# Conditioned mixture-of-experts feed-forward with shared experts and low-rank adapters

A Trainium2 kernel in raw Bass, and a series of changes to it. Each change is traced through the code, then its result is given.

The kernel handles 4096 tokens in eight chunks of 512. `phase1`, run through `chunks`, builds the conditioned hidden state, router weights and shared-expert sums; a loop over `steps` then runs eight routed experts, each over all eight chunks. The tensor engine multiplies into eight PSUM banks, the scalar engine applies Silu, Relu and Exp and makes high halves of split operands, the vector engine and gpsimd make products, sums and low halves, and the sync queue loads weights and stores results. Many operands lie in two arenas, `RA` and `FA`, whose columns serve different buffers at start-up, in `phase1` and in the routed loop. Order between engines comes from counted semaphores, and so does most order between dependent instructions of one engine.

## The inputs

The reference program's inputs, by name, type and shape:

~~~text
x: float32 [128, 32, 256]
cond_1024: float32 [128, 128]
L0_cond_W3: float32 [128, 256]
L0_cond_b3: float32 [256]
L0_cond_W2: float32 [256, 256]
L0_cond_b2: float32 [256]
L0_ffn_gate_weight: float32 [64, 256]
L0_ffn_inv_mapping: int32 [8, 8]
L0_ffn_mask_up_W: float32 [8, 256, 8]
L0_ffn_gate_W: float32 [8, 176, 256]
L0_ffn_gate_qa: float32 [8, 8, 8, 256]
L0_ffn_gate_qb: float32 [8, 8, 176, 8]
L0_ffn_gate_scale: float32 [8, 176]
L0_ffn_up_W: float32 [8, 176, 256]
L0_ffn_up_qa: float32 [8, 8, 8, 256]
L0_ffn_up_qb: float32 [8, 8, 176, 8]
L0_ffn_up_scale: float32 [8, 176]
L0_ffn_down_W: float32 [8, 256, 176]
L0_ffn_down_qa: float32 [8, 8, 8, 176]
L0_ffn_down_qb: float32 [8, 8, 256, 8]
L0_ffn_down_scale: float32 [8, 256]
L0_ffn_sh_gate_W: float32 [352, 256]
L0_ffn_sh_up_W: float32 [352, 256]
L0_ffn_sh_down_W: float32 [256, 352]
~~~

## The kernel

This version passes the check below. Parts that the changes do not touch are left out, as marked.

~~~python
from contextlib import ExitStack, nullcontext
import concourse.bass as bass
from concourse import mybir
F32 = mybir.dt.float32
F32R = mybir.dt.float32r
I32 = mybir.dt.int32
ALU = mybir.AluOpType
ACT = mybir.ActivationFunctionType
AX = mybir.AxisListType.X
P = 128
BATCH, SEQ, H, COND = 128, 32, 256, 128
TOKENS = BATCH * SEQ
CH = 512
NCH = TOKENS // CH
CB = CH // SEQ
TT = CH // P
KH = H // P
E, F, K, R, TOPK = 64, 8, 8, 8, 6
KR = K * R
I = 176
TAIL = I - P
CW = KR + TAIL
ISH = 2 * I
SB = [(0, ISH - 2 * P), (ISH - 2 * P, P), (ISH - P, P)]
ROUTER = slice(P - E // 2, P)
assert SB[0][1] == ROUTER.start
XA, XGA, XC, XUB, XW = 0, P, 2 * P, 2 * P + CW, 3 * P + CW
QB = KH * XW
QGA, QGC, QUC, QUB = QB, QB + P, QB + P + CW, QB + P + 2 * CW
QW = 2 * P + 2 * CW
DN = QB + QW
SPLIT = DN + 2 * H
PIECES = NCH - 2
PW = -(-SPLIT // (2 * PIECES)) * 2
SPLITW = PW * PIECES
ADR = SPLITW
MU = ADR + 2 * KR
RAWW = MU + KH * P
SGW = 3 * 2 * P
BW2, BSG, BSD = 0, KH * H, KH * H + KH * SGW
BOOT = BSD + 3 * H
CONSTS = P + 3
NEG = -1.0e9
GONE = -3.0e38
ABSENT = 3.0e38
class Unit:
    def __init__(self, e, c, k, p, w):
        self.e, self.c, self.k, self.p, self.w = e, c, k, p, w
        self.now, self.last, self.same = k + 1, k + p, k
def steps(eng):
    def unit(i, t, j=0):
        return Unit(i * 2 + t // NCH, j * 2 + t % NCH, i * NCH + (j + t // 2), t % 2, (t // NCH) % 2)
    yield None, unit(0, 0), unit(0, 1), (0, None), None
    pairs = F // 2
    with eng.Fori(0, pairs) as i:
        for t0 in (0, NCH):
            with eng.Fori(0, (NCH - 2) // 2) as j:
                for t in (t0 + 1, t0 + 2):
                    yield unit(i, t - 1, j), unit(i, t, j), unit(i, t + 1, j), (t, j), i < pairs - 1
            for t in (t0 + NCH - 1, t0 + NCH):
                yield unit(i, t - 1), unit(i, t), unit(i, t + 1), (t, None), i < pairs - 1
def build(nc, xT, condT, W3, vecs, consts, inv, boot, raw_d, scale_d, outT):
    soft_d = nc.dram_tensor("soft_scratch", (NCH * (E + F), CH), F32, kind="Internal").ap()
    packed_d = nc.dram_tensor("packed_scratch", (NCH * 3 * E, CH), F32, kind="Internal").ap()
    with ExitStack() as ctx:
        def sb(name, cols, dt=F32):
            return ctx.enter_context(nc.sbuf_tensor(name, [P, cols], dt))
        def carve(arena, sizes):
            out, at = [], 0
            for n in sizes:
                out.append(arena[:, at:at + n])
                at += n
            assert at <= arena.shape[1], (at, arena.shape)
            return out
# ... lines 75 to 81 left out
        scb = sb("scales", QW + H)
        q = sb("q_emb", KH * BATCH)[:, :].rearrange("p (k b) -> p k b", k=KH)
        cst = sb("consts", CONSTS)
        eye, lomask, rowno = cst[:, 0:P], cst[:, P:P + 1], cst[:, P + 1:P + 3]
        onehot = sb("onehot", 2 * E)
        vec = sb("vectors", 2 * KH)
        unused = sb("unused", KH)
        b3s, b2s = vec[:, 0:KH], vec[:, KH:2 * KH]
        tail2 = sb("tail_hi_lo", CH, F32R)
        RA = sb("arena_r", 16 * CH + 2 * SPLITW, F32R)
        FA = sb("arena_f", 13 * CH)
        used = 2 * KH * CH + CH + 5 * TT * E + TT * (E + F) + TT * E + 2 * CH + TT * 8 + 2 * TT + 2 * TT * F + KH * CB
        LEFT = 13 * CH - used - CH
# ... lines 95 to 105 left out
        xc = xc_.rearrange("p (k t) -> p k t", k=KH)
        hf = hf_.rearrange("p (k t) -> p k t", k=KH)
        lg, ex, rep, wsel, z, st, top = (v.rearrange("p (j e) -> p j e", j=TT)
                                         for v in (lg, ex, rep, wsel, z, st, top))
        W3s, cTs, invs = sS[:, 0:H], sS[:, H:H + BATCH], z[:, 0, :].bitcast(I32)
        invf, invn = ex[:, 0, :], ex[:, 1, :]
        SDraw = FA[:, used:used + 3 * H]
        r2 = carve(RA, [CH] * 16 + [2 * SPLITW])
        Vg, Vu, Xg, Xu, Ahi, Alo, Rhi, Rlo = (r2[2 * n:2 * n + 2] for n in range(8))
        Wt = [W_even[:, :].rearrange("p (s m) -> p s m", s=2), r2[16].rearrange("p (s m) -> p s m", s=2)]
        f2 = carve(FA, [CH] * 13)
        wexp, wdn, scl = (f2[2 * n:2 * n + 2] for n in range(3))
        ap, sA, sC, mA, mC, adc, adp = f2[6:13]
        PS = ctx.enter_context(nc.psum_tensor("ps", [P, 8, CH], F32))
        pC, pA, pB, pG, pad, pa = (PS[:, n, :] for n in range(6))
        pY = PS[:, 6:8, :]
        APK = slice(P - 32, P - 32 + 3 * K)
        TAILS = slice(KR, CW)
        def sem(name):
            return ctx.enter_context(nc.semaphore(name))
        def sems(names):
            return [sem(n) for n in names.split()]
        def pairs(names):
            return [[sem(n + "_even"), sem(n + "_odd")] for n in names.split()]
        (q_in, consts_in, x_in, w2_in, sg_in, sd_in, raw_in, soft_out, y_out) = sems(
            "q_in consts_in x_in w2_in sg_in sd_in raw_in soft_out y_out")
        (inv_f, inv_n, inv_w, inv_c, onehot_ok, q_mm, q_ok, boot_hi, w2_lo, boot_lo, xc_hi0, h_hi0, hf0_ok) = sems(
            "inv_f inv_n inv_w inv_c onehot_ok q_mm q_ok boot_hi w2_lo boot_lo xc_hi0 h_hi0 hf0_ok")
        (vsum_ok, xsum_ok, xc0_ok, xc_ok, xc_hi, xc_lo, h_mm, hf_ok, h_hi, h_lo, rl_zero, rl_cp, tl_mm, lg_ok) = sems(
            "vsum_ok xsum_ok xc0_ok xc_ok xc_hi xc_lo h_mm hf_ok h_hi h_lo rl_zero rl_cp tl_mm lg_ok")
        (top_ok, absent_ok, rep_ok, dl_ok, ex_ok, sm_ok, rs_ok, wsel_ok, wn_ok, wT_mm, wT_cp, fl_mm) = sems(
            "top_ok absent_ok rep_ok dl_ok ex_ok sm_ok rs_ok wsel_ok wn_ok wT_mm wT_cp fl_mm")
        (z_neg, z_all, tot_ok, gm_ok, z_sub, z_exp, gs_ok, gr_ok, soft_ok, sT_mm, sT_cp, s_hi, s_lo) = sems(
            "z_neg z_all tot_ok gm_ok z_sub z_exp gs_ok gr_ok soft_ok sT_mm sT_cp s_hi s_lo")
# ... lines 140 to 148 left out
        def f32(v):
            return v.bitcast(F32)
        def when(eng, t, steps_, cond):
            return eng.If(cond) if t in steps_ else nullcontext()
        def real(e):
            if isinstance(e, int):
                return e
            return nc.s_assert_within(e, 0, F - 1, skip_runtime_bounds_check_because="left out in the last pair")
        def chunks(eng, body):
            body(0, True, False)
            with eng.Fori(1, NCH - 1) as c:
                body(c, False, False)
            body(NCH - 1, False, True)
        block = ctx.enter_context(nc.Block())
        @block.sync
        def _(sp):
            sp.dma_start(y[:, :, 0:CH], xT[:, :, 0:CH]).then_inc(x_in, 16)
            sp.dma_start(W3s, W3).then_inc(q_in, 16)
            sp.dma_start(raw[:, BW2:BSG], boot[:, BW2:BSG]).then_inc(w2_in, 16)
            sp.dma_start(raw[:, BSG:BSD], boot[:, BSG:BSD]).then_inc(sg_in, 16)
            sp.dma_start(SDraw, boot[:, BSD:BOOT]).then_inc(sd_in, 16)
            with sp.Fori(1, NCH) as c:
                sp.wait_ge(x_in, c * 16)
                sp.dma_start(y[:, :, bass.ds(c * CH, CH)], xT[:, :, bass.ds(c * CH, CH)]).then_inc(x_in, 16)
            def load_split(e):
                e = real(e)
                sp.dma_start(raw[:, 0:SPLITW], raw_d[bass.ds(e * P, P), 0:SPLITW]).then_inc(raw_in, 16)
            def load_rest(e):
                e = real(e)
                sp.dma_start(raw[:, ADR:RAWW], raw_d[bass.ds(e * P, P), ADR:RAWW]).then_inc(raw_in, 16)
                row = scale_d[bass.ds(e, 1), :]
                sp.dma_start(scb[:, :], bass.AP(row.tensor, row.offset, [[0, P], [1, QW + H]])).then_inc(raw_in, 16)
            sp.wait_ge(boot_hi, 3)
            sp.wait_ge(w2_lo, 1)
            sp.wait_ge(boot_lo, 2)
            load_split(0)
            load_rest(0)
            def store(c):
                sp.wait_ge(sT_cp, c + 1)
                sp.dma_start(soft_d[bass.ds(c * (E + F), E + F), :], sTs[0:E + F, :]).then_inc(soft_out, 16)
                sp.wait_ge(s_hi, c + 1)
                sp.dma_start(packed_d[bass.ds(c * 3 * E, E), :], f32(sfs[0:E, 0, :])).then_inc(soft_out, 16)
                sp.dma_start(packed_d[bass.ds(c * 3 * E + 2 * E, E), :], f32(sfs[0:E, 0, :])).then_inc(soft_out, 16)
                sp.wait_ge(s_lo, c + 1)
                sp.dma_start(packed_d[bass.ds(c * 3 * E + E, E), :], f32(sfs[0:E, 1, :])).then_inc(soft_out, 16)
            def next_split(e):
                sp.wait_ge(piece_hi, e * PIECES)
                sp.wait_ge(piece_lo, e * PIECES)
                sp.wait_ge(g_mm, e)
                load_split(e)
            def next_rest(e):
                sp.wait_ge(adw_hi, e)
                sp.wait_ge(adw_lo, e)
                load_rest(e)
# ... lines 203 to 227 left out
            for prev, cur, nxt, (t, _j), more in steps(sp):
                if prev is None:
                    sp.wait_ge(soft_out, 64 * (NCH - 2))
                    sp.wait_ge(sg_mm, 3 * NCH)
                    sp.wait_ge(wn_ok, NCH)
                    sp.wait_ge(zeros_ok, 2)
                    load_unit(cur)
                    load_unit(nxt)
# ... lines 236 to 255 left out
        def _(pe):
            def product(out, parts, first=True, last=True):
                for n, (lhsT, rhs) in enumerate(parts):
                    mm = pe.matmul(out, lhsT, rhs, start=first and n == 0, stop=last and n == len(parts) - 1)
                return mm
            def three(w_hi, w_lo, v_hi, v_lo):
                return [(w_hi, v_hi), (w_lo, v_hi), (w_hi, v_lo)]
            pe.wait_ge(q_in, 16 * 3)
            for m in range(KH):
                mm = product(PS[:, 2, m * BATCH:(m + 1) * BATCH], [(W3s[:, m * P:(m + 1) * P], cTs)])
            mm.then_inc(q_mm, 1)
            def h_products(c):
                pe.wait_ge(xc_hi, c + 1)
                pe.wait_ge(xc_lo, c + 1)
                pe.wait_ge(hf_ok, c)
                for m in range(KH):
                    ms = slice(m * P, (m + 1) * P)
                    product(PS[:, m, :], [x for k in range(KH) for x in
                                               three(W2s[:, 0, k, ms], W2s[:, 1, k, ms], xcs[:, 0, k, :], xcs[:, 1, k, :])]).then_inc(h_mm, 1)
            def h_of(c):
                return [[hs[:, s, k, bass.ds(c * CH, CH)] for k in range(KH)] for s in (0, 1)]
            pe.wait_ge(boot_hi, 1)
            pe.wait_ge(w2_lo, 1)
            h_products(0)
            pe.wait_ge(consts_in, 16 * 2)
            pe.wait_ge(onehot_ok, 1)
            pe.wait_ge(boot_hi, 3)
            pe.wait_ge(boot_lo, 2)
            def shared_up(c, b):
                hh, hl = h_of(c)
# ... lines 286 to 288 left out
                for g in (0, 1):
                    ms = slice((2 * b + g) * P, (2 * b + g + 1) * P)
                    mm = product(PS[:, 4 + g, :], [x for k in range(KH) for x in
                                                     three(SGs[:, 0, k, ms], SGs[:, 1, k, ms], hh[k], hl[k])])
                mm.then_inc(sg_mm, 1)
            def shared_down(c, b):
                n = SB[b][1]
# ... lines 296 to 299 left out
                for m in range(KH):
                    ms = slice(m * P, (m + 1) * P)
                    mm = product(PS[:, 6 + m, :], three(SDs[0:n, 0, b, ms], SDs[0:n, 1, b, ms],
                                                        hSs[0:n, b, 0, :], hSs[0:n, b, 1, :]),
                                 first=b == 0, last=b == 2)
                mm.then_inc(sy_mm, 1)
            def gather(c):
                pe.wait_ge(wT_cp, c + 1)
                for j in range(TT // 2):
                    mm = product(PS[:, 3, (TT // 2 + j) * P:(TT // 2 + j + 1) * P],
                                 [(wTs[:, j * P:(j + 1) * P], onehot[:, :])])
                mm.then_inc(fl_mm, 1)
            def groups_to_rows(c):
                pe.wait_ge(soft_ok, c + 1)
                pe.wait_ge(tot_ok, c + 1)
                pe.wait_ge(sT_cp, c)
                for j in range(TT):
                    mm = pe.transpose(PS[0:E + F, 2, j * P:(j + 1) * P], st[:, j, :], eye)
                mm.then_inc(sT_mm, 1)
            def g_products(e, bank):
                pe.wait_ge(raw_in, e * 48 + 48)
                pe.wait_ge(a3_ok, e)
                pe.wait_ge(g3g_ok, e)
                pe.wait_ge(g3u_ok, e)
                product(bank[:, 0:XW], [(raw[:, MU + k * P:MU + (k + 1) * P], raw[:, k * XW:(k + 1) * XW])
                                        for k in range(KH)]).then_inc(g_mm, 1)
            def phase1(c, first, last):
                pe.wait_ge(h_hi, c + 1)
                pe.wait_ge(h_lo, c + 1)
                shared_up(c, 0)
                if not first:
                    gather(c - 1)
                    shared_down(c - 1, 2)
                pe.wait_ge(rl_cp, c + 1)
                pe.wait_ge(tot_ok, c)
                pe.wait_ge(z_all, c)
                for j in range(TT):
                    mm = pe.transpose(PS[:, 3, j * P:(j + 1) * P], RLs[:, j * P:(j + 1) * P], eye)
                mm.then_inc(tl_mm, 1)
                shared_up(c, 1)
                if last:
                    pe.wait_ge(hf_ok, NCH)
                    g_products(0, pA)
                else:
                    h_products(c + 1)
                shared_up(c, 2)
                shared_down(c, 0)
                if not first and not last:
                    groups_to_rows(c - 1)
                shared_down(c, 1)
                if last:
                    groups_to_rows(c - 1)
                pe.wait_ge(wn_ok, c + 1)
                pe.wait_ge(lg_ok, c + 1)
                for j in range(TT // 2):
                    mm = pe.transpose(PS[:, 3, j * P:(j + 1) * P], wsel[:, 2 * j:2 * j + 2, :], eye)
                mm.then_inc(wT_mm, 1)
            chunks(pe, phase1)
            def w(n, s, at, width=P, rows=slice(0, P)):
                return Wt[n.w][rows, s, at:at + width]
            def from_h(n, at, width=P):
                hh, hl = h_of(n.c)
                return [x for k in range(KH) for x in
                        three(w(n, 0, k * XW + at, width), w(n, 1, k * XW + at, width), hh[k], hl[k])]
# ... lines 364 to 372 left out
            def down_adapter(n, fresh):
# ... lines 374 to 381 left out
                product(pad, [(ADt[0:CW, n.w, 1, :], tail2[0:CW, :]),
                              (ADt[:, n.w, 0, :], Ahi[n.p]), (ADt[:, n.w, 0, :], Alo[n.p])]).then_inc(ad_mm[n.p], 1)
            def gate_up(n, fresh, starting=False):
                packed = slice(0, KR + 3 * K)
                if fresh:
                    pe.wait_ge(g3g_ok, n.e + 1)
                    pe.wait_ge(g3u_ok, n.e + 1)
                pe.wait_ge(mulC[1 - n.p], n.last)
                product(pC[0:CW, :], from_h(n, XC, CW), last=False)
                pe.wait_ge(vg_hi[n.p], n.now)
# ... lines 392 to 398 left out
                product(pC[0:CW, :], [
                    (w(n, 0, QGC, CW), Vg[n.p]), (w(n, 1, QGC, CW, packed), Xg[n.p][packed, :]),
                    (w(n, 0, QUC, CW), Vu[n.p]), (w(n, 1, QUC, CW, up), Xu[n.p][up, :])],
                    first=False).then_inc(gC_mm[n.p], 1)
                if starting:
                    groups_to_rows(NCH - 1)
# ... lines 405 to 412 left out
            def down(n):
# ... lines 414 to 418 left out
                pe.wait_ge(loC[n.p], n.now)
                pe.wait_ge(ad_hi[n.p], n.now)
                pe.wait_ge(ad_lo[n.p], n.now)
                r = slice(0, CW)
                for m in range(KH):
                    dR = DN + H + m * P
                    mm = product(pY[:, m, :], three(w(n, 0, dR, P, r), w(n, 1, dR, P, r), Rhi[n.p][r, :], Rlo[n.p][r, :]),
                                 first=False)
                mm.then_inc(y_mm[n.p], 1)
            for prev, cur, nxt, (t, _j), more in steps(pe):
                if prev is None:
                    pe.wait_ge(s_mul, 3 * NCH)
                    adapters_in(cur, True)
                    gather(NCH - 1)
# ... lines 433 to 446 left out
                    with pe.If(more):
                        g_products(cur.e + 1, pG)
        @block.scalar
        def _(act):
            def copy(out, in_):
                return act.activation(out, in_, ACT.Copy)
            def load_silu():
                act.activation(unused[:, :], b2s, ACT.Silu)
            act.dma_start(cTs, condT).then_inc(q_in, 16)
            act.dma_start(vec[:, :], vecs).then_inc(q_in, 16)
            act.dma_start(cst[:, :], consts).then_inc(consts_in, 16)
            act.dma_start(invs, bass.AP(inv.tensor, 0, [[0, P], [1, E]])).then_inc(consts_in, 16)
            act.wait_ge(w2_in, 16)
            copy(W2s[:, 0].rearrange("p k m -> p (k m)"), raw[:, BW2:BSG]).then_inc(boot_hi, 1)
            def condition_high(c):
                act.wait_ge(xc0_ok, c + 1)
                act.wait_ge(xc_ok, c + 1)
                act.wait_ge(h_mm, c * KH)
                copy(xcs[:, 0], xc).then_inc(xc_hi, 1)
            def h_high(c):
                act.wait_ge(h_hi, c)
                act.wait_ge(h_lo, c)
                for m in range(KH):
                    act.wait_ge(h_mm, c * KH + m + 1)
                    last = act.activation(hf[:, m, :], PS[:, m, :], ACT.Relu, bias=b2s[:, m:m + 1])
                last.then_inc(hf_ok, 1)
                act.wait_ge(hf_ok, c + 1)
                copy(hs[:, 0, :, bass.ds(c * CH, CH)], hf).then_inc(h_hi, 1)
            act.wait_ge(xc0_ok, 1)
            copy(xcs[:, 0, 0], xc[:, 0]).then_inc(xc_hi0, 1)
            act.wait_ge(xc_ok, 1)
            copy(xcs[:, 0, 1], xc[:, 1]).then_inc(xc_hi, 1)
            act.wait_ge(sg_in, 16)
            copy(SGs[:, 0].rearrange("p k m -> p (k m)"), raw[:, BSG:BSD]).then_inc(boot_hi, 1)
            act.wait_ge(sd_in, 16)
            copy(SDs[:, 0].rearrange("p b m -> p (b m)"), SDraw).then_inc(boot_hi, 1)
            for m in range(KH):
                act.wait_ge(h_mm, m + 1)
                act.activation(hf[:, m, :], PS[:, m, :], ACT.Relu, bias=b2s[:, m:m + 1]
                               ).then_inc((hf0_ok, hf_ok)[m], 1)
                act.wait_ge((hf0_ok, hf_ok)[m], 1)
                copy(hs[:, 0, m, 0:CH], hf[:, m, :]).then_inc((h_hi0, h_hi)[m], 1)
            load_silu()
            act.wait_ge(boot_hi, 3)
            act.wait_ge(boot_lo, 2)
            def shared_silu(c, b):
                n = SB[b][1]
                act.wait_ge(sg_mm, c * 3 + b + 1)
                act.wait_ge(s_mul, c * 3 + b)
                act.activation(sS[0:n, :], PS[0:n, 4, :], ACT.Silu).then_inc(s_sil, 1)
            def shared_high(c, b, first):
                n = SB[b][1]
                act.wait_ge(s_mul, c * 3 + b + 1)
                if not first:
                    act.wait_ge(sy_mm, c * 3 + b - 2)
                copy(hSs[0:n, b, 0, :], mS[0:n, :]).then_inc(s_ahi, 1)
            def routed_rows(c):
                act.wait_ge(wT_mm, c + 1)
                act.wait_ge(fl_mm, c)
                copy(wTs, PS[:, 3, 0:TT * E]).then_inc(wT_cp, 1)
            def groups_exp(c):
                act.wait_ge(z_sub, c + 1)
                act.activation(z, z, ACT.Exp).then_inc(z_exp, 1)
            def group_rows(c):
                act.wait_ge(sT_mm, c + 1)
                act.wait_ge(soft_out, c * 64)
                act.wait_ge(s_lo, c)
                copy(sTs[0:E + F, :], PS[0:E + F, 2, :]).then_inc(sT_cp, 1)
            def group_rows_high(c):
                act.wait_ge(sT_cp, c + 1)
                copy(sfs[0:E, 0, :], sTs[0:E, :]).then_inc(s_hi, 1)
# ... lines 518 to 520 left out
                act.wait_ge(g3g_ok, e)
                act.wait_ge(g3u_ok, e)
                copy(Gh[:, :], bank[:, 0:XW]).then_inc(g_hi, 1)
            def phase1(c, first, last):
                if not first:
                    routed_rows(c - 1)
                shared_silu(c, 0)
                act.wait_ge(tl_mm, c)
                act.wait_ge(rl_zero, 1)
                copy(RLs[0:E // 2, :], PS[ROUTER, 4, :])
                copy(RLs[E // 2:E, :], PS[ROUTER, 5, :]).then_inc(rl_cp, 1)
                if not last:
                    condition_high(c + 1)
                shared_high(c, 0, first)
                shared_silu(c, 1)
                if last:
                    g_high(0, pA)
                act.wait_ge(dl_ok, c + 1)
                act.activation(ex, ex, ACT.Exp).then_inc(ex_ok, 1)
                if not first:
                    groups_exp(c - 1)
                shared_high(c, 1, first)
                if not last:
                    h_high(c + 1)
                shared_silu(c, 2)
                if not first:
                    group_rows(c - 1)
                shared_high(c, 2, first)
                if not first:
                    group_rows_high(c - 1)
            chunks(act, phase1)
            routed_rows(NCH - 1)
            def adapters_high(n):
                g, u = slice(0, KR), slice(KR, P)
                act.wait_ge(ap_ok[n.p], n.now)
                act.wait_ge(gB_mm[n.p], n.same)
                copy(Vg[n.p][g, :], ap[g, :]).then_inc(vg_hi[n.p], 1)
                copy(Vu[n.p][u, :], ap[u, :]).then_inc(vu_hi[n.p], 1)
            def adapters_high_again(n):
                g, u = slice(0, KR), slice(KR, P)
                copy(Xg[n.p][g, :], ap[g, :]).then_inc(xg_hi[n.p], 1)
                copy(Xu[n.p][u, :], ap[u, :]).then_inc(xu_hi[n.p], 1)
            def tail_silu(n):
                act.wait_ge(gC_mm[n.p], n.now)
                act.wait_ge(mulC[1 - n.p], n.last)
                act.activation(sC[TAILS, :], pC[0:TAIL, :], ACT.Silu).then_inc(silC[n.p], 1)
            for prev, cur, nxt, (t, _j), more in steps(act):
                if prev is None:
                    act.wait_ge(sg_mm, 3 * NCH)
                    adapters_high(cur)
                    groups_exp(NCH - 1)
                    adapters_high_again(cur)
                    load_silu()
                    act.wait_ge(zeros_ok, 4)
                    tail_silu(cur)
                    group_rows(NCH - 1)
                    group_rows_high(NCH - 1)
                    adapters_high(nxt)
                else:
                    act.wait_ge(ad_mm[prev.p], prev.now)
                    act.wait_ge(ad_sum[1 - prev.p], prev.last)
                    copy(adc[0:KR, :], pad[KR:P, :]).then_inc(ad_cp[prev.p], 1)
                    with when(act, t, (15, 16), more):
                        adapters_high(nxt)
                    act.wait_ge(adp_ok[prev.p], prev.now)
                    act.wait_ge(y_mm[prev.p], prev.same)
                    copy(Rhi[prev.p][0:KR, :], adp[0:KR, :]).then_inc(ad_hi[prev.p], 1)
                    with when(act, t, (16,), more):
                        tail_silu(cur)
                with when(act, t, (15, 16), more):
                    adapters_high_again(nxt)
                with when(act, t, (16,), more):
                    act.wait_ge(gA_mm[cur.p], cur.now)
                    act.wait_ge(mulA[1 - cur.p], cur.last)
                    act.activation(sA, pA, ACT.Silu).then_inc(silA[cur.p], 1)
                    act.wait_ge(mulC[cur.p], cur.now)
                    act.wait_ge(y_mm[cur.p], cur.same)
                    copy(Rhi[cur.p][TAILS, :], mC[TAILS, :]).then_inc(hiC[cur.p], 1)
                    act.wait_ge(ad_mm[1 - cur.p], cur.last)
                    copy(tail2[0:TAIL, :], mC[TAILS, :]).then_inc(thiC[cur.p], 1)
                    act.wait_ge(mulA[cur.p], cur.now)
                    copy(Ahi[cur.p], mA).then_inc(hiA[cur.p], 1)
                    act.wait_ge(loC[cur.p], cur.now)
                    copy(tail2[TAILS, :], f32(Rlo[cur.p][TAILS, :])).then_inc(tloC[cur.p], 1)
                if prev is None:
                    g_high(1)
# ... lines 607 to 610 left out
        def _(dve):
            sub = ALU.subtract
            def condition_sums(c):
                xs = y[:, :, bass.ds(c * CH, CH)].rearrange("p k (b s) -> p k b s", s=SEQ)
                dve.wait_ge(x_in, c * 16 + 16)
                dve.wait_ge(xsum_ok, c)
                dve.tensor_reduce(vs.rearrange("p (k b) -> p k b", k=KH), xs, AX, ALU.add).then_inc(vsum_ok, 1)
            def condition_xsum(c):
                xs = y[:, :, bass.ds(c * CH, CH)].rearrange("p k (b s) -> p k b s", s=SEQ)
                dve.wait_ge(vsum_ok, c + 1)
                dve.wait_ge(xc_hi, c)
                dve.wait_ge(xc_lo, c)
                for k in reversed(range(KH)):
                    last = dve.scalar_tensor_tensor(
                        xc[:, k, :].rearrange("p (b s) -> p b s", s=SEQ), xs[:, k], float(SEQ),
                        vs[:, k * CB:(k + 1) * CB].unsqueeze(2).broadcast_to([P, CB, SEQ]), ALU.mult, ALU.add)
                last.then_inc(xsum_ok, 1)
            def condition_q(c, k, ok):
                dve.wait_ge(xsum_ok, c + 1)
                dve.wait_ge(q_ok, 1)
                v = xc[:, k, :].rearrange("p (b s) -> p b s", s=SEQ)
                qc = q[:, k, bass.ds(c * CB, CB)].unsqueeze(2).broadcast_to([P, CB, SEQ])
                dve.tensor_tensor(v, v, qc, ALU.mult).then_inc(ok, 1)
            condition_sums(0)
            condition_xsum(0)
            dve.wait_ge(q_in, 16 * 3)
            dve.wait_ge(q_mm, 1)
            for m in range(KH):
                last = dve.tensor_scalar(q[:, m, :], PS[:, 2, m * BATCH:(m + 1) * BATCH], b3s[:, m:m + 1], 0.0,
                                         ALU.add, ALU.max)
            last.then_inc(q_ok, 1)
            condition_q(0, 0, xc0_ok)
            condition_q(0, 1, xc_ok)
            dve.wait_ge(boot_hi, 1)
            dve.tensor_tensor(W2s[:, 1].rearrange("p k m -> p (k m)"), raw[:, BW2:BSG],
                              f32(W2s[:, 0].rearrange("p k m -> p (k m)")), sub).then_inc(w2_lo, 1)
            dve.wait_ge(xc_hi0, 1)
            dve.tensor_tensor(xcs[:, 1, 0], xc[:, 0], f32(xcs[:, 0, 0]), sub)
            dve.wait_ge(xc_hi, 1)
            dve.tensor_tensor(xcs[:, 1, 1], xc[:, 1], f32(xcs[:, 0, 1]), sub).then_inc(xc_lo, 1)
            dve.wait_ge(consts_in, 16 * 2)
            dve.tensor_copy(invf, invs).then_inc(inv_f, 1)
            dve.wait_ge(inv_f, 1)
            dve.tensor_scalar(invn, invf, 0.0, float(E), ALU.is_lt, ALU.mult).then_inc(inv_n, 1)
            dve.wait_ge(inv_n, 1)
            dve.tensor_tensor(invf, invf, invn, ALU.add).then_inc(inv_w, 1)
            dve.wait_ge(inv_w, 1)
            dve.tensor_scalar(invf, invf, 0.0, float(E - 1), ALU.max, ALU.min).then_inc(inv_c, 1)
            dve.wait_ge(inv_c, 1)
            for n in (0, 1):
                last = dve.tensor_scalar(onehot[:, n * E:(n + 1) * E], invf, rowno[:, n:n + 1], None, ALU.is_equal)
            last.then_inc(onehot_ok, 1)
            dve.wait_ge(h_hi0, 1)
            dve.tensor_tensor(hs[:, 1, 0, 0:CH], hf[:, 0], f32(hs[:, 0, 0, 0:CH]), sub)
            dve.wait_ge(h_hi, 1)
            dve.tensor_tensor(hs[:, 1, 1, 0:CH], hf[:, 1], f32(hs[:, 0, 1, 0:CH]), sub).then_inc(h_lo, 1)
            def shared_mul(c, b):
                n = SB[b][1]
                dve.wait_ge(s_sil, c * 3 + b + 1)
                dve.wait_ge(s_ahi, c * 3 + b)
                dve.wait_ge(s_alo, c * 3 + b)
                dve.tensor_tensor(mS[0:n, :], PS[0:n, 5, :], sS[0:n, :], ALU.mult).then_inc(s_mul, 1)
            def by_group(v):
                return v.rearrange("p j (f k) -> p (j f) k", k=K)
            def groups_masked(c):
# ... lines 676 to 682 left out
                dve.wait_ge(z_neg, c + 1)
                dve.tensor_tensor(z, z, flat, ALU.add).then_inc(z_all, 1)
            def groups_less_max(c):
                dve.wait_ge(z_all, c + 1)
                dve.tensor_reduce(gm, by_group(z), AX, ALU.max).then_inc(gm_ok, 1)
                dve.wait_ge(gm_ok, c + 1)
                dve.tensor_tensor(by_group(z), by_group(z), gm.unsqueeze(2).broadcast_to([P, TT * F, K]), sub
                                  ).then_inc(z_sub, 1)
            def groups_normalised(c):
                dve.wait_ge(z_exp, c + 1)
                dve.tensor_reduce(gs, by_group(z), AX, ALU.add).then_inc(gs_ok, 1)
                dve.wait_ge(gs_ok, c + 1)
                dve.reciprocal(gs, gs).then_inc(gr_ok, 1)
# ... lines 696 to 700 left out
            def shared_add(c):
                yc = y[:, :, bass.ds(c * CH, CH)]
                dve.wait_ge(sy_mm, c * 3 + 3)
                dve.tensor_tensor(yc, yc, pY, ALU.add).then_inc(sy_add, 1)
            def g_rows(rows, e, out, cols, ok, bank):
                dve.wait_ge(g_hi, e + 1)
                dve.scalar_tensor_tensor(out[rows, :], f32(Gh[rows, cols]), lomask[rows, :], bank[rows, cols],
                                         ALU.mult, ALU.add).then_inc(ok, 1)
            low, high = slice(0, 3 * K), slice(KR, KR + 3 * K)
            def g_adapters(e, wp, bank=pG):
                g_rows(APK, e, A3[:, wp, :], slice(XA, XA + P), a3_ok, bank)
            def g_gate_up(e, wp, bank=pG):
                dve.wait_ge(piece_lo, e * PIECES + PIECES)
                g_rows(high, e, Wt[wp][:, 1, QGA:QGA + P + CW], slice(XGA, XGA + P + CW), g3g_ok, bank)
                g_rows(low, e, Wt[wp][:, 1, QUB:QUB + P], slice(XUB, XUB + P), g3u_ok, bank)
            def phase1(c, first, last):
                if not last:
                    condition_sums(c + 1)
                if not first:
                    shared_mul(c - 1, 2)
                if not last:
                    condition_xsum(c + 1)
                    condition_q(c + 1, 0, xc0_ok)
                if not first:
                    groups_masked(c - 1)
                shared_mul(c, 0)
                dve.wait_ge(tl_mm, c + 1)
                dve.wait_ge(dl_ok, c)
                dve.wait_ge(rep_ok, c)
                dve.tensor_copy(lg, PS[:, 3, :].rearrange("p (j s) -> p j s", j=TT)[:, :, 0:E]).then_inc(lg_ok, 1)
                dve.wait_ge(lg_ok, c + 1)
                if not first:
                    groups_less_max(c - 1)
                for j in range(TT):
                    mx = dve.max(top[:, j, :], lg[:, j, :])
                mx.then_inc(top_ok, 1)
                dve.wait_ge(top_ok, c + 1)
                dve.memset(top[:, :, TOPK:8], ABSENT).then_inc(absent_ok, 1)
                dve.wait_ge(absent_ok, c + 1)
                dve.wait_ge(ex_ok, c)
                dve.wait_ge(wsel_ok, c)
                dve.tensor_tensor(ex, lg, top[:, :, 0:1].broadcast_to([P, TT, E]), sub).then_inc(dl_ok, 1)
                for j in range(TT):
                    mr = dve.match_replace(rep[:, j, :], top[:, j, :], lg[:, j, :], GONE)
                mr.then_inc(rep_ok, 1)
                shared_mul(c, 1)
                if not first:
                    shared_add(c - 1)
                dve.wait_ge(ex_ok, c + 1)
                dve.tensor_reduce(sm, ex, AX, ALU.add).then_inc(sm_ok, 1)
                dve.wait_ge(sm_ok, c + 1)
                dve.reciprocal(rs, sm).then_inc(rs_ok, 1)
                dve.wait_ge(rep_ok, c + 1)
                dve.wait_ge(wT_mm, c)
                dve.scalar_tensor_tensor(wsel, rep, GONE / 2, ex, ALU.is_le, ALU.mult).then_inc(wsel_ok, 1)
                dve.wait_ge(wsel_ok, c + 1)
                dve.wait_ge(rs_ok, c + 1)
                dve.tensor_tensor(wsel, wsel, rs.unsqueeze(2).broadcast_to([P, TT, E]), ALU.mult).then_inc(wn_ok, 1)
                if not first:
                    groups_normalised(c - 1)
                if last:
                    shared_mul(c, 2)
                    g_adapters(0, 0, pA)
                    g_gate_up(0, 0, pA)
# ... lines 765 to 787 left out
            for prev, cur, nxt, (t, _j), more in steps(dve):
# ... lines 789 to 799 left out
                if prev is not None:
# ... lines 801 to 803 left out
                    dve.wait_ge(ad_lo[1 - n.p], n.last)
                    dve.tensor_tensor(adp[0:KR, :], pad[0:KR, :], adc[0:KR, :], ALU.add).then_inc(ad_sum[n.p], 1)
                    dve.wait_ge(ad_sum[n.p], n.now)
                    dve.wait_ge(wdn_in[n.p], n.same * 16 + 16)
# ... lines 808 to 818 left out
                if prev is None:
                    dve.wait_ge(zeros_ok, 4)
                with when(dve, t, (16,), more):
                    n = cur
# ... lines 823 to 825 left out
                    dve.wait_ge(loC[1 - n.p], n.last)
                    dve.tensor_tensor(mC[TAILS, :], pC[TAILS, :], sC[TAILS, :], ALU.mult).then_inc(mulC[n.p], 1)
                    dve.wait_ge(hiC[n.p], n.now)
                    dve.wait_ge(y_mm[n.p], n.same)
# ... lines 830 to 836 left out
                    dve.wait_ge(hiA[n.p], n.now)
                    dve.tensor_tensor(Alo[n.p], mA, f32(Ahi[n.p]), sub).then_inc(loA[n.p], 1)
                if prev is not None:
                    add_y(prev)
# ... lines 841 to 843 left out
                if t in (8, 16):
                    with dve.If(more):
                        g_adapters(cur.e + 1, 1 - cur.w)
        @block.gpsimd
        def _(pool):
            sub = ALU.subtract
            pool.memset(RLs, 0.0).then_inc(rl_zero, 1)
            def condition(c):
                pool.wait_ge(q_ok, 1)
                pool.wait_ge(xsum_ok, c + 1)
                v = xc[:, 1, :].rearrange("p (b s) -> p b s", s=SEQ)
                qc = q[:, 1, bass.ds(c * CB, CB)].unsqueeze(2).broadcast_to([P, CB, SEQ])
                pool.tensor_tensor(v, v, qc, ALU.mult).then_inc(xc_ok, 1)
                pool.wait_ge(xc_hi, c + 1)
                pool.tensor_tensor(xcs[:, 1], xc, f32(xcs[:, 0]), sub).then_inc(xc_lo, 1)
            def h_low(c):
                pool.wait_ge(h_hi, c + 1)
                cols = bass.ds(c * CH, CH)
                pool.tensor_tensor(hs[:, 1, :, cols], hf, f32(hs[:, 0, :, cols]), sub).then_inc(h_lo, 1)
            def fold(e):
                pool.wait_ge(raw_in, e * 48 + 48)
                pool.tensor_tensor(raw[:, QB:QB + QW], raw[:, QB:QB + QW], scb[:, 0:QW], ALU.mult).then_inc(foldQ, 1)
                r = raw[0:KR, DN + H:DN + 2 * H]
                pool.tensor_tensor(r, r, scb[0:KR, QW:QW + H], ALU.mult).then_inc(foldR, 1)
            def piece(e, wp, z, before):
                cols = bass.ds(z * PW, PW)
                pool.wait_ge(foldQ, e + 1)
                pool.wait_ge(foldR, e + 1)
                if before is not None:
                    pool.wait_ge(y_mm[1], before)
                pool.tensor_copy(Wt[wp][:, 0, cols], raw[:, cols]).then_inc(piece_hi, 1)
                pool.wait_ge(piece_hi, e * PIECES + z + 1)
                pool.tensor_tensor(Wt[wp][:, 1, cols], raw[:, cols], f32(Wt[wp][:, 0, cols]), sub).then_inc(piece_lo, 1)
            def adapter_weights(e, wp):
                src = raw[:, ADR:MU].rearrange("p (k m) -> p k m", k=2)
                pool.tensor_copy(ADt[:, wp, :, 0:KR], src).then_inc(adw_hi, 1)
                pool.wait_ge(adw_hi, e + 1)
                pool.tensor_tensor(ADt[:, wp, :, KR:P], src, f32(ADt[:, wp, :, 0:KR]), sub).then_inc(adw_lo, 1)
            pool.wait_ge(boot_hi, 2)
            pool.tensor_tensor(SGs[:, 1].rearrange("p k m -> p (k m)"), raw[:, BSG:BSD],
                               f32(SGs[:, 0].rearrange("p k m -> p (k m)")), sub).then_inc(boot_lo, 1)
            pool.wait_ge(boot_hi, 3)
            pool.tensor_tensor(SDs[:, 1].rearrange("p b m -> p (b m)"), SDraw,
                               f32(SDs[:, 0].rearrange("p b m -> p (b m)")), sub).then_inc(boot_lo, 1)
            def shared_low(c, b):
                n = SB[b][1]
                pool.wait_ge(s_ahi, c * 3 + b + 1)
                pool.tensor_tensor(hSs[0:n, b, 1, :], mS[0:n, :], f32(hSs[0:n, b, 0, :]), sub).then_inc(s_alo, 1)
            def group_rows_low(c):
                pool.wait_ge(s_hi, c + 1)
                pool.wait_ge(soft_out, c * 64)
                pool.tensor_tensor(sfs[0:E, 1, :], sTs[0:E, :], f32(sfs[0:E, 0, :]), sub).then_inc(s_lo, 1)
            def phase1(c, first, last):
                if last:
                    adapter_weights(0, 0)
                else:
                    condition(c + 1)
                shared_low(c, 0)
                if not first and not last:
                    piece(0, 0, c - 1, None)
                shared_low(c, 1)
                if not last:
                    h_low(c + 1)
                else:
                    pool.wait_ge(sg_mm, 3 * NCH)
                    for p in (0, 1):
                        pool.memset(f32(Xu[p][0:KR, :]), 0.0).then_inc(zeros_ok, 1)
                shared_low(c, 2)
                if first:
                    fold(0)
                else:
                    group_rows_low(c - 1)
            chunks(pool, phase1)
            pool.memset(f32(tail2[:, :]), 0.0).then_inc(zeros_ok, 1)
            pool.wait_ge(sT_mm, NCH)
            pool.wait_ge(fl_mm, NCH)
            pool.memset(sC, 0.0).then_inc(zeros_ok, 1)
            pool.wait_ge(zeros_ok, 4)
            for prev, cur, nxt, (t, j), more in steps(pool):
                with when(pool, t, (16,), more):
                    pool.wait_ge(scl_in[cur.p], cur.same * 16 + 16)
                    pool.wait_ge(silC[cur.p], cur.now)
                    pool.tensor_tensor(sC, sC, scl[cur.p], ALU.mult).then_inc(scC[cur.p], 1)
                    if prev is None:
                        group_rows_low(NCH - 1)
# ... lines 929 to 944 left out
def kernel(x, cond_1024, L0_cond_W3, L0_cond_b3, L0_cond_W2, L0_cond_b2, L0_ffn_gate_weight, L0_ffn_inv_mapping,
# ... lines 946 to 952 left out
    def tiles(a):
        return a.reshape(-1, P, a.shape[-1]).transpose(1, 0, 2)
    def T(a):
        return np.swapaxes(np.asarray(a), -1, -2)
    def rk(a):
        return np.asarray(a).transpose(0, 3, 1, 2).reshape(F, KR, a.shape[2])
# ... lines 959 to 1023 left out
    args = [nc.dram_tensor(n, a.shape, mybir.dt.from_np(a.dtype), kind="ExternalInput").ap() for n, a in arrays.items()]
    out = nc.dram_tensor("out_T", (P, KH, TOKENS), F32, kind="ExternalOutput").ap()
# ... lines 1026 to 1029 left out
~~~

## The check

Each version is built for the chip and then run in the instruction-level simulator with its race detector on. The run must end, and the outputs must be finite and agree with the reference within bounds. A version can fail by a data race (a PSUM bank conflict among them), a semaphore race, a deadlock, NaN or inf, wrong values, a read of memory that it has not written, or a refusal by the build. The simulator fills memory that was never written with NaN and refuses most reads of bytes that still belong to an earlier tile.

## Change 1, to the kernel above

~~~diff
--- before.py
+++ after.py
@@ -173,11 +173,10 @@
             def load_split(e):
                 e = real(e)
                 sp.dma_start(raw[:, 0:SPLITW], raw_d[bass.ds(e * P, P), 0:SPLITW]).then_inc(raw_in, 16)
-            def load_rest(e):
-                e = real(e)
-                sp.dma_start(raw[:, ADR:RAWW], raw_d[bass.ds(e * P, P), ADR:RAWW]).then_inc(raw_in, 16)
                 row = scale_d[bass.ds(e, 1), :]
                 sp.dma_start(scb[:, :], bass.AP(row.tensor, row.offset, [[0, P], [1, QW + H]])).then_inc(raw_in, 16)
+            def load_rest(e):
+                sp.dma_start(raw[:, ADR:RAWW], raw_d[bass.ds(real(e) * P, P), ADR:RAWW]).then_inc(raw_in, 16)
             sp.wait_ge(boot_hi, 3)
             sp.wait_ge(w2_lo, 1)
             sp.wait_ge(boot_lo, 2)
@@ -486,9 +485,6 @@
                                ).then_inc((hf0_ok, hf_ok)[m], 1)
                 act.wait_ge((hf0_ok, hf_ok)[m], 1)
                 copy(hs[:, 0, m, 0:CH], hf[:, m, :]).then_inc((h_hi0, h_hi)[m], 1)
-            load_silu()
-            act.wait_ge(boot_hi, 3)
-            act.wait_ge(boot_lo, 2)
             def shared_silu(c, b):
                 n = SB[b][1]
                 act.wait_ge(sg_mm, c * 3 + b + 1)
@@ -570,7 +566,6 @@
                     adapters_high(cur)
                     groups_exp(NCH - 1)
                     adapters_high_again(cur)
-                    load_silu()
                     act.wait_ge(zeros_ok, 4)
                     tail_silu(cur)
                     group_rows(NCH - 1)
~~~

The change moves the `scb` load from `load_rest` into `load_split`, and takes out both `load_silu()` calls together with the scalar engine's waits on `boot_hi` and `boot_lo` before `chunks`. Two things are to be checked: whether every read of `scb` by `fold` ends before the next `load_split` overwrites it, and whether the scalar engine's first `shared_silu` still follows all boot reads of the bytes it writes.

`fold(e)` reads `scb` in two instructions, one raising `foldQ` and one raising `foldR`. Every `piece` of expert e waits for both at `e + 1` before it copies, and an expert has PIECES = 6 pieces. `next_split(e)` waits for `piece_hi` and `piece_lo` at 6e, so both folds of expert e − 1 have ended before `load_split(e)` rewrites `scb`. `raw_in` still gains 3 × 16 = 48 per expert, the step that `fold` and `g_products` count in.

`sS` also holds `W3s` and `cTs`, read by the `q` matmuls. `shared_silu(0, 0)` waits for `sg_mm` at 1, raised by the last matmul of the first `shared_up`. Ahead of it the tensor engine waits for `boot_hi` at 3, `w2_lo` at 1 and `boot_lo` at 2, so the copies and subtractions from `raw` and `SDraw` have ended. The `q` matmuls come earlier there, and the Trainium skill's page "TensorE: Matmul & The Clock Gate" says matmuls complete in program order.

The deleted waits were thus already implied by `sg_mm`; the deleted Silus wrote only `unused` and raised no semaphore.

Verdict: it passes the check.

Result: the version passed the check.

## Change 2, to the kernel above

~~~diff
--- before.py
+++ after.py
@@ -456,6 +456,11 @@
             act.dma_start(vec[:, :], vecs).then_inc(q_in, 16)
             act.dma_start(cst[:, :], consts).then_inc(consts_in, 16)
             act.dma_start(invs, bass.AP(inv.tensor, 0, [[0, P], [1, E]])).then_inc(consts_in, 16)
+            act.wait_ge(q_in, 16 * 3)
+            act.wait_ge(q_mm, 1)
+            for m in range(KH):
+                last = act.activation(q[:, m, :], PS[:, 2, m * BATCH:(m + 1) * BATCH], ACT.Relu, bias=b3s[:, m:m + 1])
+            last.then_inc(q_ok, 1)
             act.wait_ge(w2_in, 16)
             copy(W2s[:, 0].rearrange("p k m -> p (k m)"), raw[:, BW2:BSG]).then_inc(boot_hi, 1)
             def condition_high(c):
@@ -633,17 +638,7 @@
                 dve.tensor_tensor(v, v, qc, ALU.mult).then_inc(ok, 1)
             condition_sums(0)
             condition_xsum(0)
-            dve.wait_ge(q_in, 16 * 3)
-            dve.wait_ge(q_mm, 1)
-            for m in range(KH):
-                last = dve.tensor_scalar(q[:, m, :], PS[:, 2, m * BATCH:(m + 1) * BATCH], b3s[:, m:m + 1], 0.0,
-                                         ALU.add, ALU.max)
-            last.then_inc(q_ok, 1)
             condition_q(0, 0, xc0_ok)
-            condition_q(0, 1, xc_ok)
-            dve.wait_ge(boot_hi, 1)
-            dve.tensor_tensor(W2s[:, 1].rearrange("p k m -> p (k m)"), raw[:, BW2:BSG],
-                              f32(W2s[:, 0].rearrange("p k m -> p (k m)")), sub).then_inc(w2_lo, 1)
             dve.wait_ge(xc_hi0, 1)
             dve.tensor_tensor(xcs[:, 1, 0], xc[:, 0], f32(xcs[:, 0, 0]), sub)
             dve.wait_ge(xc_hi, 1)
@@ -848,12 +843,13 @@
         def _(pool):
             sub = ALU.subtract
             pool.memset(RLs, 0.0).then_inc(rl_zero, 1)
-            def condition(c):
+            def condition_q(c):
                 pool.wait_ge(q_ok, 1)
                 pool.wait_ge(xsum_ok, c + 1)
                 v = xc[:, 1, :].rearrange("p (b s) -> p b s", s=SEQ)
                 qc = q[:, 1, bass.ds(c * CB, CB)].unsqueeze(2).broadcast_to([P, CB, SEQ])
                 pool.tensor_tensor(v, v, qc, ALU.mult).then_inc(xc_ok, 1)
+            def condition_low(c):
                 pool.wait_ge(xc_hi, c + 1)
                 pool.tensor_tensor(xcs[:, 1], xc, f32(xcs[:, 0]), sub).then_inc(xc_lo, 1)
             def h_low(c):
@@ -879,6 +875,10 @@
                 pool.tensor_copy(ADt[:, wp, :, 0:KR], src).then_inc(adw_hi, 1)
                 pool.wait_ge(adw_hi, e + 1)
                 pool.tensor_tensor(ADt[:, wp, :, KR:P], src, f32(ADt[:, wp, :, 0:KR]), sub).then_inc(adw_lo, 1)
+            condition_q(0)
+            pool.wait_ge(boot_hi, 1)
+            pool.tensor_tensor(W2s[:, 1].rearrange("p k m -> p (k m)"), raw[:, BW2:BSG],
+                               f32(W2s[:, 0].rearrange("p k m -> p (k m)")), sub).then_inc(w2_lo, 1)
             pool.wait_ge(boot_hi, 2)
             pool.tensor_tensor(SGs[:, 1].rearrange("p k m -> p (k m)"), raw[:, BSG:BSD],
                                f32(SGs[:, 0].rearrange("p k m -> p (k m)")), sub).then_inc(boot_lo, 1)
@@ -897,7 +897,8 @@
                 if last:
                     adapter_weights(0, 0)
                 else:
-                    condition(c + 1)
+                    condition_q(c + 1)
+                    condition_low(c + 1)
                 shared_low(c, 0)
                 if not first and not last:
                     piece(0, 0, c - 1, None)
~~~

The change moves the computation of `q` to the scalar engine, and moves the first chunk's second `xc` product and the low half of `W2s` to gpsimd. Two things are to be checked: whether each half of `xc` is multiplied by `q` exactly once per chunk before it is split, and whether the new order of waits on `q_ok`, `xsum_ok`, `boot_hi` and `w2_lo` lets every engine proceed.

For chunk 0 the vector engine runs `condition_q(0, 0, xc0_ok)` on `xc[:, 0]`, and gpsimd runs its own `condition_q(0)` on `xc[:, 1]`, raising `xc_ok`; the vector engine's `condition_q(0, 1, xc_ok)` is gone. The scalar engine splits half 0 after `xc0_ok` at 1 and half 1 after `xc_ok` at 1. For chunks 1 to 7, `phase1` has one call per half, and `condition_high` waits for both counts at `c + 1`. Each half is multiplied eight times over eight chunks, always before its split.

The tensor engine raises `q_mm` after waiting only for `q_in` at 48. The scalar engine then writes `q`, raises `q_ok`, and reaches `boot_hi` 1 after `w2_in`. The vector engine raises `xsum_ok` from `x_in` alone, so both `condition_q` calls proceed and free the scalar engine's waits for `xc0_ok` and `xc_ok`. Gpsimd next needs `boot_hi` at 1, which the scalar engine raises before it waits for either `xc` count, and gives `w2_lo`; `boot_hi` 2 and 3 follow from `sg_in` and `sd_in`. Each wait is met by an earlier event of this chain.

Verdict: it passes the check.

Result: the version passed the check.

## Change 3, on top of change 2

~~~diff
--- before.py
+++ after.py
@@ -85,7 +85,7 @@
         eye, lomask, rowno = cst[:, 0:P], cst[:, P:P + 1], cst[:, P + 1:P + 3]
         onehot = sb("onehot", 2 * E)
         vec = sb("vectors", 2 * KH)
-        unused = sb("unused", KH)
+        seed = sb("table_seed", 2)
         b3s, b2s = vec[:, 0:KH], vec[:, KH:2 * KH]
         tail2 = sb("tail_hi_lo", CH, F32R)
         RA = sb("arena_r", 16 * CH + 2 * SPLITW, F32R)
@@ -129,8 +129,9 @@
             return [[sem(n + "_even"), sem(n + "_odd")] for n in names.split()]
         (q_in, consts_in, x_in, w2_in, sg_in, sd_in, raw_in, soft_out, y_out) = sems(
             "q_in consts_in x_in w2_in sg_in sd_in raw_in soft_out y_out")
-        (inv_f, inv_n, inv_w, inv_c, onehot_ok, q_mm, q_ok, boot_hi, w2_lo, boot_lo, xc_hi0, h_hi0, hf0_ok) = sems(
-            "inv_f inv_n inv_w inv_c onehot_ok q_mm q_ok boot_hi w2_lo boot_lo xc_hi0 h_hi0 hf0_ok")
+        (inv_f, inv_n, inv_w, inv_c, onehot_ok, q_mm, q_ok) = sems("inv_f inv_n inv_w inv_c onehot_ok q_mm q_ok")
+        (seed_ok, boot_hi, w2_lo, boot_lo, xc_hi0, hf0_ok, h_hi0) = sems(
+            "seed_ok boot_hi w2_lo boot_lo xc_hi0 hf0_ok h_hi0")
         (vsum_ok, xsum_ok, xc0_ok, xc_ok, xc_hi, xc_lo, h_mm, hf_ok, h_hi, h_lo, rl_zero, rl_cp, tl_mm, lg_ok) = sems(
             "vsum_ok xsum_ok xc0_ok xc_ok xc_hi xc_lo h_mm hf_ok h_hi h_lo rl_zero rl_cp tl_mm lg_ok")
         (top_ok, absent_ok, rep_ok, dl_ok, ex_ok, sm_ok, rs_ok, wsel_ok, wn_ok, wT_mm, wT_cp, fl_mm) = sems(
@@ -167,9 +168,11 @@
             sp.dma_start(raw[:, BW2:BSG], boot[:, BW2:BSG]).then_inc(w2_in, 16)
             sp.dma_start(raw[:, BSG:BSD], boot[:, BSG:BSD]).then_inc(sg_in, 16)
             sp.dma_start(SDraw, boot[:, BSD:BOOT]).then_inc(sd_in, 16)
-            with sp.Fori(1, NCH) as c:
+            def load_x(c):
                 sp.wait_ge(x_in, c * 16)
                 sp.dma_start(y[:, :, bass.ds(c * CH, CH)], xT[:, :, bass.ds(c * CH, CH)]).then_inc(x_in, 16)
+            load_x(1)
+            load_x(2)
             def load_split(e):
                 e = real(e)
                 sp.dma_start(raw[:, 0:SPLITW], raw_d[bass.ds(e * P, P), 0:SPLITW]).then_inc(raw_in, 16)
@@ -183,6 +186,8 @@
             sp.wait_ge(boot_lo, 2)
             load_split(0)
             load_rest(0)
+            with sp.Fori(3, NCH) as c:
+                load_x(c)
             def store(c):
                 sp.wait_ge(sT_cp, c + 1)
                 sp.dma_start(soft_d[bass.ds(c * (E + F), E + F), :], sTs[0:E + F, :]).then_inc(soft_out, 16)
@@ -270,8 +275,9 @@
                 pe.wait_ge(hf_ok, c)
                 for m in range(KH):
                     ms = slice(m * P, (m + 1) * P)
-                    product(PS[:, m, :], [x for k in range(KH) for x in
-                                               three(W2s[:, 0, k, ms], W2s[:, 1, k, ms], xcs[:, 0, k, :], xcs[:, 1, k, :])]).then_inc(h_mm, 1)
+                    parts = [x for k in range(KH) for x in
+                             three(W2s[:, 0, k, ms], W2s[:, 1, k, ms], xcs[:, 0, k, :], xcs[:, 1, k, :])]
+                    product(PS[:, m, :], parts).then_inc(h_mm, 1)
             def h_of(c):
                 return [[hs[:, s, k, bass.ds(c * CH, CH)] for k in range(KH)] for s in (0, 1)]
             pe.wait_ge(boot_hi, 1)
@@ -451,11 +457,13 @@
             def copy(out, in_):
                 return act.activation(out, in_, ACT.Copy)
             def load_silu():
-                act.activation(unused[:, :], b2s, ACT.Silu)
+                act.wait_ge(seed_ok, 1)
+                act.activation(seed[:, 1:2], seed[:, 0:1], ACT.Silu)
             act.dma_start(cTs, condT).then_inc(q_in, 16)
             act.dma_start(vec[:, :], vecs).then_inc(q_in, 16)
             act.dma_start(cst[:, :], consts).then_inc(consts_in, 16)
             act.dma_start(invs, bass.AP(inv.tensor, 0, [[0, P], [1, E]])).then_inc(consts_in, 16)
+            load_silu()
             act.wait_ge(q_in, 16 * 3)
             act.wait_ge(q_mm, 1)
             for m in range(KH):
@@ -491,7 +499,6 @@
                                ).then_inc((hf0_ok, hf_ok)[m], 1)
                 act.wait_ge((hf0_ok, hf_ok)[m], 1)
                 copy(hs[:, 0, m, 0:CH], hf[:, m, :]).then_inc((h_hi0, h_hi)[m], 1)
-            load_silu()
             act.wait_ge(boot_hi, 3)
             act.wait_ge(boot_lo, 2)
             def shared_silu(c, b):
@@ -842,6 +849,7 @@
         @block.gpsimd
         def _(pool):
             sub = ALU.subtract
+            pool.memset(seed[:, 0:1], 0.0).then_inc(seed_ok, 1)
             pool.memset(RLs, 0.0).then_inc(rl_zero, 1)
             def condition_q(c):
                 pool.wait_ge(q_ok, 1)
~~~

The change feeds `load_silu` from a new `seed` buffer zeroed by gpsimd, calls it earlier, and issues the `xT` loads from the fourth chunk onward after the first expert's loads. Two things are to be checked: whether `seed[:, 0:1]` is written before every Silu that reads it, and whether `boot_hi`, `w2_lo` and `boot_lo` reach their awaited values without those later loads.

`pool.memset(seed[:, 0:1], 0.0)` is the first gpsimd instruction; it waits for nothing and raises `seed_ok` to 1. `load_silu` begins with `act.wait_ge(seed_ok, 1)`, and it is called twice: after the scalar engine's four DMA issues, and in the first routed step. Both calls read only `seed[:, 0:1]` and write `seed[:, 1:2]`, so each reads a zero already stored.

The sync queue issues chunks 0, 1 and 2 of `xT`, then waits for `boot_hi` at 3, `w2_lo` at 1 and `boot_lo` at 2. The scalar engine's path to `boot_hi` 3 needs `seed_ok`, `q_in`, `q_mm`, `w2_in`, `xc0_ok` at 1, `xc_ok` at 1, `sg_in` and `sd_in`. The two `xc` counts belong to chunk 0 and rest on `condition_sums(0)`, which needs `x_in` at 16. Gpsimd needs `boot_hi` at 1, 2 and 3 for `w2_lo` and both `boot_lo` increments. No chunk after the first enters.

`load_x(3)` then waits for `x_in` at 48, which the first three loads supply, and `condition_sums(3)` waits for 64 only in `phase1(2)`.

Verdict: it passes the check.

Result: the version passed the check.

## Change 4, on top of change 2

~~~diff
--- before.py
+++ after.py
@@ -262,8 +262,7 @@
                 return [(w_hi, v_hi), (w_lo, v_hi), (w_hi, v_lo)]
             pe.wait_ge(q_in, 16 * 3)
             for m in range(KH):
-                mm = product(PS[:, 2, m * BATCH:(m + 1) * BATCH], [(W3s[:, m * P:(m + 1) * P], cTs)])
-            mm.then_inc(q_mm, 1)
+                product(PS[:, 2, m * BATCH:(m + 1) * BATCH], [(W3s[:, m * P:(m + 1) * P], cTs)]).then_inc(q_mm, 1)
             def h_products(c):
                 pe.wait_ge(xc_hi, c + 1)
                 pe.wait_ge(xc_lo, c + 1)
@@ -457,8 +456,8 @@
             act.dma_start(cst[:, :], consts).then_inc(consts_in, 16)
             act.dma_start(invs, bass.AP(inv.tensor, 0, [[0, P], [1, E]])).then_inc(consts_in, 16)
             act.wait_ge(q_in, 16 * 3)
-            act.wait_ge(q_mm, 1)
             for m in range(KH):
+                act.wait_ge(q_mm, m + 1)
                 last = act.activation(q[:, m, :], PS[:, 2, m * BATCH:(m + 1) * BATCH], ACT.Relu, bias=b3s[:, m:m + 1])
             last.then_inc(q_ok, 1)
             act.wait_ge(w2_in, 16)
~~~

The change increments `q_mm` after each of the two `q` matmuls, and has the scalar engine wait for `m + 1` before each Relu. Two things are to be checked: whether the scalar engine's read of `PS[:, 2, 0:BATCH]` is kept apart from the second matmul's write to the same bank, and whether `q_ok` still rises only after both halves of `q` are written.

A bank of `PS` holds CH = 512 fp32 values, 2048 bytes, so `PS[:, 2, 0:128]` and `PS[:, 2, 128:256]` lie in one bank on the same 128 partitions. The first matmul now raises `q_mm` to 1, and the second follows with no wait in between. The scalar engine's first Relu waits for `q_mm` at 1, not 2. It may thus read columns 0 to 127 while the second matmul writes columns 128 to 255.

The Trainium skill's PSUM page says that two engines may not access one bank and quadrant at once, even at disjoint columns, and that the hardware does not arbitrate. In the version it starts from, `q_mm` rose once, after the second matmul, so neither Relu could meet a write.

`q_ok` is attached to `last`, the Relu with m = 1, which waits for `q_mm` at 2; the same page calls the scalar engine's queue strict FIFO, so the first Relu is ahead of it. That place holds, but it orders later readers of `q`. The first Relu and the second matmul remain unordered in bank 2.

Verdict: it fails with a data race.

Result: the version failed with a data race.

~~~text
PsumBankConflict: PSUM bank conflict (core 0): Activation READ(ps) and the earlier PE WRITE(ps) both use PSUM bank 2, partitions 0-31, and nothing orders them: the earlier instruction is PE instruction #2 and engine Activation is only synchronized with PE instructions through #1. Two engines may not access one 2048-byte PSUM bank within the same 32-partition quadrant at the same time, reads included and whether or not their bytes overlap (here partitions 0-127 on PE and 0-127 on Activation): the bank is one single-ported RAM per partition and the hardware does not arbitrate. On trn2 the NEFF runs to completion and NRT reports TRAINIUM_NC_ERROR_TYPE_PSUM_COLLISION (NRT_EXEC_COMPLETED_WITH_ERR, code 1004), a colliding read can return corrupted data and a colliding Activation or DVE write is mostly dropped; measured for every pairing of a PE write, an Activation read or write and a DVE read or write in one block, clean across quadrants and across banks. Order the two with a semaphore wait, or put them on different banks. (neuron-cc's scheduler fences such pairs, in a pass concourse does not run; Tile serializes the accesses to each PSUM bank.)
[cut]
~~~
